# A change to a kernel

A Trainium2 kernel in raw Bass. Each change is traced through the code before it is run; then its result is given, and at the end why.

## The inputs

The reference program's inputs, by name, type and shape:

~~~text
L0_attn_query: float32 [16, 256, 128]
L0_attn_key: float32 [2, 256, 128]
L0_attn_value: float32 [2, 256, 128]
L0_attn_in_proj_weight: float32 [384, 128]
L0_attn_out_proj_weight: float32 [128, 128]
L0_ffn_router_w: float32 [8, 128]
L0_ffn_expert_fc: float32 [8, 128, 512]
L0_ffn_expert_proj: float32 [8, 128, 512]
L1_attn_key_in: float32 [8, 256, 128]
L1_attn_value: float32 [8, 256, 128]
L1_attn_qkv_w: float32 [384, 128]
L1_attn_qkv_b: float32 [384]
L1_attn_off_w: float32 [32, 128]
L1_attn_lin2_w: float32 [1, 32]
L1_attn_lin2_b: float32 [1]
L1_ffn_gate_w: float32 [8, 128]
L1_ffn_ln_w: float32 [128]
L1_ffn_ln_b: float32 [128]
L1_ffn_fc1s: float32 [8, 512, 128]
L1_ffn_b1s: float32 [8, 512]
L1_ffn_fc2s: float32 [8, 128, 512]
L1_ffn_b2s: float32 [8, 128]
~~~

## The kernel

This version passes the check below. Parts that the changes do not touch are left out, as marked.

~~~python
import concourse.bass as bass
from concourse import mybir
from contextlib import ExitStack
f32 = mybir.dt.float32
bf16 = mybir.dt.bfloat16
i32 = mybir.dt.int32
ALU = mybir.AluOpType
ACT = mybir.ActivationFunctionType
AX = mybir.AxisListType
D = 128
T = 256
NTOK = 4096
NB = NTOK // T
NT = NTOK // 128
H0 = 16
DH0 = D // H0
BIG = 1e30
# ... lines 18 to 30 left out
class Steps:
    def __init__(self, eng, sem, seq, total):
        self.eng, self.sem, self.base, self.total, self.done = eng, sem, seq.n * total, total, 0
    def __call__(self, ins):
        self.done += 1
        assert self.done <= self.total
        ins.then_inc(self.sem, 1)
        self.eng.wait_ge(self.sem, self.base + self.done)
def hold(A, eng):
    eng.sem_inc(A["held"], 1)
def attention0(nc, A, xT_in, x1d, qkd, wqkvT, woT, wo_cols, routerT, logits, preload, NB=NB):
    ctx = ExitStack()
    with ctx:
        def sb(name, shape, dt=f32):
            return ctx.enter_context(nc.sbuf_tensor("a0_" + name, shape, dt))
        def sem(name):
            A["a0_sems"].append(ctx.enter_context(nc.semaphore("a0_" + name)))
            return A["a0_sems"][-1]
        ident, identb = A["ident"], A["identb"]
# ... lines 50 to 81 left out
        w_in, wq_scaled, centred, consts = sem("w_in"), sem("wq_scaled"), sem("centred"), sem("consts")
        filled, ks_set, va_set = sem("filled"), sem("ks_set"), sem("va_set")
        x_in = [sem(f"x_in{c}") for c in range(len(CHUNKS))]
        hml_out = [sem(f"hml_out{p}") for p in range(2)]
        stack_in = [sem(f"stack_in{q}") for q in range(NQ)]
        rows_in = [sem(f"rows_in{q}") for q in range(NQ)]
        x1_out = [sem(f"x1_out{p}") for p in range(2)]
        (qk_ps, qk_high, qk_rest, qk_mid, qk_low, v_ps, v_sb, a_ps, a_max, m_step, ms_sb, mT_ps, mT_sb, s_ps, probs, masked,
         pv_done, o_sb, otr_ps, rc_sb, on_sb, onT_ps, onT_sb, y_ps, st_sb, mv_sb, ve_sb, rs_sb, nr_sb, x1_sb, lg_sb, pre_ps,
         pre_sb) = (sem(n) for n in (
# ... lines 92 to 108 left out
        place = {(sem_.num, unit): n for n, (sem_, unit) in enumerate(taken)}
# ... lines 110 to 117 left out
        def _(sp):
            for c, (lo, hi) in enumerate(CHUNKS):
                sp.dma_start(xT[:, T * lo:T * hi], xT_in[:, T * lo:T * hi]).then_inc(x_in[c], 16)
# ... lines 121 to 165 left out
        def _(pool):
# ... lines 167 to 170 left out
            g.memset(A["below"][:], 1.0).then_inc(filled, 1)
            pool.wait_ge(filled, 1)
            g.affine_select(out=identb[:], in_=identb[:], pattern=[[-1, 128]], compare_op=ALU.not_equal, fill=1.0,
                            base=0, channel_multiplier=1)
            g.affine_select(out=maskA[:], in_=maskA[:], pattern=[[0, 2], [-1, 128]], compare_op=ALU.is_ge,
                            fill=-BIG, base=0, channel_multiplier=1)
            g.affine_select(out=ident[:], in_=ident[:], pattern=[[-1, 128]], compare_op=ALU.not_equal, fill=1.0,
                            base=0, channel_multiplier=1).then_inc(consts, 1)
            g.affine_select(out=A["below"][:], in_=A["below"][:], pattern=[[1, 128]], compare_op=ALU.is_gt,
                            fill=0.0, base=0, channel_multiplier=-1)
# ... lines 181 to 183 left out
            g.memset(A["onesb"][:], 1.0).then_inc(A["consts"], 1)
            def causal(b, u):
                pool.wait_ge(probs, HP * b + u + 1)
                diagonal = pr[u][:].rearrange("p x (k e) q -> p (x k) e q", e=2)[:, :, 0, :]
                g.affine_select(out=diagonal, in_=diagonal, pattern=[[0, 4], [1, 128]], compare_op=ALU.is_ge,
                                fill=0.0, base=0, channel_multiplier=-1).then_inc(masked, 1)
# ... lines 190 to 211 left out
        def _(pe):
            mm = nc.tensor.matmul
            pe.wait_ge(w_in, 64)
            pe.wait_ge(consts, 1)
# ... lines 216 to 349 left out
        def _(act):
# ... lines 351 to 353 left out
            def router_weights():
# ... lines 355 to 359 left out
                act.wait_ge(consts, 1)
                a.copy(idr[:, 0:D], ident[:]).then_inc(pre_sb, 1)
# ... lines 362 to 414 left out
        def _(dve):
# ... lines 416 to 426 left out
            dve.wait_ge(consts, 1)
            v.tensor_scalar(centre[:], ident[:], 1.0 / D, None, ALU.subtract).then_inc(centred, 1)
# ... lines 429 to 437 left out
            for i in STEPS:
                V, P, B, F = batch(i + 1), batch(i + 3), batch(i), batch(i - 1)
                for s in range(HP):
                    m = max_unit(i, s)
                    if m:
# ... lines 443 to 445 left out
                        v.tensor_reduce(mx[b % 2][:, :, u, :], psR[:, r:r + 2, 0:384].rearrange("p x (k c) -> p x k c", c=128),
                                        AX.X, ALU.max).then_inc(a_max, 1)
# ... lines 448 to 455 left out
                    if s == 3 and V is not None:
# ... lines 457 to 464 left out
                        v.tensor_tensor(z[:, :, 1], w[:, :, :, 0:2], z[:, :, 0], ALU.subtract).then_inc(ms_sb, 1)
                    if s == 3 and F is not None:
                        normalise(F, 1)
                    if s == 5 and F is not None:
# ... lines 469 to 481 left out
                        v.tensor_scalar(ve[:], mv[:, :, 1:2], EPS, None, ALU.add).then_inc(ve_sb, 1)
E8 = 8
NS = NTOK // 128 + E8
F0 = 512
def rank_tokens(nc, pe, ps, ones, below, hot, done, start_wait=None):
    mm = nc.tensor.matmul
    for t in range(NT):
        n = NT - t
        src = hot[:, t, :].unsqueeze(1).broadcast_to([128, n, E8])
        last = mm(ps[:, t + 1:NT + 1, :], ones[:], src, start=(t == 0), stop=True, skip_group_check=True)
    mm(ps[:, 0:NT, :], below[:], hot[:], start=False, stop=True, skip_group_check=True).then_inc(done, 1)
def route0(nc, A, x1d, xs, logits, slot, tile_expert, early):
    ctx = ExitStack()
    with ctx:
        def sb(name, shape, dt=f32):
            return ctx.enter_context(nc.sbuf_tensor("r0_" + name, shape, dt))
        def sem(name):
            return ctx.enter_context(nc.semaphore("r0_" + name))
        top = sb("top", [128, NT, 1])
        same = sb("same", [128, NT, E8])
        first = sb("first", [128, NT, 1])
        hot = sb("hot", [128, NT, E8], bf16)
        eid = sb("eid", [128, NT, E8])
        tid = sb("tid", [128, NS, E8])
        cnt = sb("cnt", [128, E8], i32)
        tiles = sb("tiles", [128, E8])
        ends = sb("ends", [128, E8])
        base = sb("base", [128, 1, E8])
        place = sb("place", [128, NT, E8])
# ... lines 511 to 514 left out
        ps = ctx.enter_context(nc.psum_tensor("r0_ps", [128, 512], f32))
        rank = ps[:, 0:(NT + 1) * E8].rearrange("p (t e) -> p t e", e=E8)
        iotas, step, hot_sb, ranked, slots_sb, x_in, scattered = (
            sem(n) for n in ("iotas", "step", "hot_sb", "ranked", "slots_sb", "x_in", "scattered"))
# ... lines 519 to 524 left out
        def _(pool):
# ... lines 526 to 528 left out
            g.iota(eid[:], pattern=[[0, NT], [1, E8]], base=-E8, channel_multiplier=0,
                   allow_small_or_imprecise_dtypes=True)
            g.iota(tid[:], pattern=[[1, NS], [0, E8]], base=0, channel_multiplier=0,
                   allow_small_or_imprecise_dtypes=True).then_inc(iotas, 1)
# ... lines 533 to 540 left out
        def _(pe):
            pe.wait_ge(hot_sb, 1)
            rank_tokens(nc, pe, rank, A["onesb"], A["below"], hot, ranked)
        @block.vector
        def _(dve):
            v = nc.vector
            n = [0]
            def link(ins):
                n[0] += 1
                ins.then_inc(step, 1)
                dve.wait_ge(step, n[0])
            full = [128, NT, E8]
            link(v.tensor_reduce(top[:], logits[:], AX.X, ALU.max))
            link(v.tensor_tensor(same[:], logits[:], top[:].broadcast_to(full), ALU.is_equal))
            dve.wait_ge(iotas, 1)
            link(v.scalar_tensor_tensor(same[:], same[:], -float(E8), eid[:], ALU.mult, ALU.add))
            link(v.tensor_reduce(first[:], same[:], AX.X, ALU.min))
            v.scalar_tensor_tensor(hot[:], eid[:], -float(E8), first[:].broadcast_to(full), ALU.add,
                                   ALU.is_equal).then_inc(hot_sb, 1)
            dve.wait_ge(hot_sb, 1)
            dve.wait_ge(ranked, 1)
# ... lines 562 to 573 left out
def experts0(nc, A, xs, ys, fc, pj, tile_expert):
    ctx = ExitStack()
    with ctx:
        def sb(name, shape, dt=f32):
            return ctx.enter_context(nc.sbuf_tensor("e0_" + name, shape, dt))
        def sem(name):
            return ctx.enter_context(nc.semaphore("e0_" + name))
# ... lines 581 to 589 left out
        x_in = [sem(f"x_in{q}") for q in range(4)]
        y_out = [sem(f"y_out{q}") for q in range(4)]
        xT_ps, xT_sb, w1_sb, h_ps, relu_sb, h_sb, y_ps, y_sb = (
            sem(n) for n in ("xT_ps", "xT_sb", "w1_sb", "h_ps", "relu_sb", "h_sb", "y_ps", "y_sb"))
# ... lines 594 to 619 left out
        def _(pool):
            def body(s):
# ... lines 622 to 624 left out
                nc.gpsimd.tensor_copy(w1[s.q][:], fc[:, bass.ds(e, 1), :].rearrange("p o f -> p (o f)")).then_inc(w1_sb, 1)
            tiles(pool, body)
        @block.tensor
        def _(pe):
            mm = nc.tensor.matmul
            def transpose(s):
# ... lines 631 to 633 left out
                nc.tensor.transpose(psX[s.p][:, 0:128], xt[s.q][:], A["ident"][:]).then_inc(xT_ps, 1)
# ... lines 635 to 698 left out
        def _(dve):
            def body(s):
# ... lines 701 to 704 left out
                nc.vector.tensor_tensor(hT[s.p][:].rearrange("p c t -> p (c t)"), r, r, ALU.mult).then_inc(h_sb, 1)
# ... lines 706 to 711 left out
def attention1(nc, A, x1d, ys, slot, wqkvT, qkvb_col, qkvb_row, off, lin2T, lin2b, gateT, x3d, acc, logits, NB=NB):
    ctx = ExitStack()
    with ctx:
        def sb(name, shape, dt=f32):
            return ctx.enter_context(nc.sbuf_tensor("a1_" + name, shape, dt))
        def sem(name):
            return ctx.enter_context(nc.semaphore("a1_" + name))
        ident, identb = A["ident"], A["identb"]
# ... lines 720 to 726 left out
        nb = sb("nb", [128, 1])
# ... lines 728 to 761 left out
        psZ = ctx.enter_context(nc.psum_tensor("a1_psZ", [128, 512], f32))
        w_in, consts, consts_step, bias_sb = sem("w_in"), sem("consts"), sem("consts_step"), sem("bias_sb")
        x1_in = [sem(f"x1_in{p}") for p in range(2)]
        y_in = [sem(f"y_in{p}") for p in range(2)]
        x3_out = [sem(f"x3_out{p}") for p in range(2)]
        (weff_ps, weff_sb, ix_sb, z_sb, n_step, var2, r2_step, rstd2, x2_sb, x2T_ps, x2T_sb, r2T_sb, qk_ps, qk_sb, v_ps, v_sb,
         z_ps, th_sb, dx_step, mask_sb, a_ps, a_max, shift_sb, s_ps, probs, pv_done, o_sb, otr_ps, f_step, att_sb, y3_sb,
         var3, r3_step, rstd3, x3_sb, twice_sb, x3T_ps, x3T_sb, g_ps, g_sb, n3_step) = (
            sem(n) for n in "weff_ps weff_sb ix_sb z_sb n_step var2 r2_step rstd2 x2_sb x2T_ps x2T_sb r2T_sb qk_ps qk_sb v_ps v_sb "
# ... lines 771 to 778 left out
        def _(sp):
            for dst, src in ((wq, wqkvT), (bcol, qkvb_col), (wof, off), (wl, lin2T), (wg, gateT), (brow, qkvb_row)):
                sp.dma_start(dst[:], src).then_inc(w_in, 16)
            sp.dma_start(nb[:], lin2b.broadcast_to([128, 1])).then_inc(w_in, 16)
# ... lines 783 to 799 left out
        def _(pool):
            g = nc.gpsimd
            g.iota(dif[:, 0:T], pattern=[[1, T]], base=0, channel_multiplier=-1, allow_small_or_imprecise_dtypes=True)
            g.iota(dif[:, T:W1], pattern=[[1, 128]], base=0, channel_multiplier=-1,
                   allow_small_or_imprecise_dtypes=True)
            for i, w in enumerate(WINDOWS):
                g.memset(win[:, :, i], float(w) + half)
# ... lines 807 to 810 left out
            g.affine_select(out=dif[:, 0:T], in_=dif[:, 0:T], pattern=[[1, T]], compare_op=ALU.is_ge, fill=FAR,
                            base=0, channel_multiplier=-1)
            g.affine_select(out=dif[:, T:W1], in_=dif[:, T:W1], pattern=[[1, 128]], compare_op=ALU.is_ge, fill=FAR,
                            base=0, channel_multiplier=-1).then_inc(consts, 1)
            def scale_and_shift(ve, mv, rs, nr, step, b, done):
                g.tensor_tensor(rs[:], ve[:], A["mhalf"][:, 0:2], ALU.pow).then_inc(step, 1)
                pool.wait_ge(step, b + 1)
                for t in range(2):
                    ins = g.tensor_scalar(nr[:, t, :], mv[:, t, 0:1], -1.0, rs[:, t, :], ALU.mult, ALU.mult)
                ins.then_inc(done, 1)
            for i in STEPS:
                L, N, P, C, F, G = stages(i)
                if N is not None:
# ... lines 824 to 827 left out
                    g.tensor_tensor(z[N % 2][:], x1t[N % 2][:], yg[N % 2][:], ALU.add).then_inc(z_sb, 1)
                if L is not None:
# ... lines 830 to 833 left out
                    for t in range(2):
                        pool.indirect_dma_start(yg[L % 2][:, t, :], None, ys, bass.IndirectOffsetOnAxis(
# ... lines 836 to 847 left out
        def _(pe):
            mm = nc.tensor.matmul
            pe.wait_ge(w_in, 16 * 7)
            pe.wait_ge(consts, 1)
            mm(psZ[:, 0:1], wof[:], wl[:], start=True, stop=True, tile_position=(0, 0)).then_inc(weff_ps, 1)
            pe.wait_ge(weff_sb, 1)
            def rows(h):
                return slice(32 * h, 32 * h + 32)
            def scores_for_max(b):
                pe.wait_ge(mask_sb, b + 1)
# ... lines 858 to 869 left out
            def scores(b):
                pe.wait_ge(a_max, b + 1)
                for h in range(H1):
                    pe.wait_ge(shift_sb, H1 * b + h + 1)
                    for c in range(3):
                        cols = slice(128 * c, 128 * c + 128)
# ... lines 876 to 898 left out
            def tr2(ps, src):
                for t in range(2):
                    last = nc.tensor.transpose(ps[:, 128 * t:128 * t + 128], src[:, t, :], ident[:])
                return last
            for i in STEPS:
# ... lines 904 to 925 left out
                if G is not None:
# ... lines 927 to 929 left out
                    for t in range(2):
                        last = mm(psZ[:, 64 + E8 * t:64 + E8 * t + E8], x3T[:, 128 * t:128 * t + 128], wg[:], start=True,
                                  stop=True)
                    last.then_inc(g_ps, 1)
                if P is not None:
                    if G is None and P >= 3:
                        pe.wait_ge(g_sb, P - 3)
                    for t in range(2):
                        last = mm(psZ[:, t:t + 1], r2T[:, 128 * t:128 * t + 128], weff[:], start=True, stop=True)
                    last.then_inc(z_ps, 1)
                if F is not None:
# ... lines 941 to 943 left out
                    for t in range(2):
                        for hp in range(2):
                            last = nc.tensor.transpose(psM[:, 256 * t + 128 * hp:256 * t + 128 * hp + 128],
                                                       oT[:, T * hp + 128 * t:T * hp + 128 * t + 128], ident[:])
                    last.then_inc(otr_ps, 1)
                if C is not None:
                    scores(C)
# ... lines 951 to 958 left out
        def _(act):
# ... lines 960 to 962 left out
            a.mul(nbh[:], nb[:], 0.5).then_inc(bias_sb, 1)
            act.wait_ge(weff_ps, 1)
            a.copy(weff[:], psZ[:, 0:1]).then_inc(weff_sb, 1)
# ... lines 966 to 968 left out
            for i in STEPS:
# ... lines 970 to 987 left out
                if P is not None:
# ... lines 989 to 996 left out
                    a.activation(th[:, :, 0], psZ[:, 0:2], ACT.Tanh, bias=nbh[:], scale=0.5).then_inc(th_sb, 1)
                if G is not None:
                    act.wait_ge(g_ps, G + 1)
                    a.copy(logits[:, 2 * G:2 * G + 2, :], psZ[:, 64:80].rearrange("p (t e) -> p t e", e=E8)).then_inc(g_sb, 1)
# ... lines 1001 to 1032 left out
        def _(dve):
            v = nc.vector
            def norm(b, src, st, mv, ve, step, var):
                for t in range(2):
                    ins = v.bn_stats(st[:, t, :], src[:, t, :])
                ins.then_inc(step, 1)
                dve.wait_ge(step, 2 * b + 1)
                for t in range(2):
                    ins = v.bn_aggr(mv[:, t, :], st[:, t, :])
                ins.then_inc(step, 1)
                dve.wait_ge(step, 2 * b + 2)
                v.tensor_scalar(ve[:], mv[:, :, 1:2], EPS, None, ALU.add).then_inc(var, 1)
            dve.wait_ge(consts, 1)
            for i in STEPS:
                L, N, P, C, F, G = stages(i)
                if C is not None:
                    dve.wait_ge(a_ps, C + 1)
                    if C >= 1:
                        dve.wait_ge(shift_sb, H1 * C)
                    v.tensor_reduce(nm[:, 0, :], psS[:, :, 0:T], AX.X, ALU.max, negate=True)
                    v.tensor_reduce(nm[:, 1, :], psS[:, :, T:W1], AX.X, ALU.max, negate=True).then_inc(a_max, 1)
                    dve.wait_ge(a_max, C + 1)
                    if C >= 1:
                        dve.wait_ge(s_ps, C)
                    for h in range(H1):
                        v.tensor_scalar(mb[:, h, 0:T], mk[:, h, 0:T], nm[:, 0, h:h + 1], None, ALU.add)
                        v.tensor_scalar(mb[:, h, T:W1], mk[:, h, T:W1], nm[:, 1, h:h + 1], None, ALU.add
                                        ).then_inc(shift_sb, 1)
                if F is not None:
                    dve.wait_ge(otr_ps, F + 1)
                    o = psM[:].rearrange("p (t h r) -> p t h r", t=2, r=64)
                    v.reciprocal(rc[:], o[:, :, :, DH1]).then_inc(f_step, 1)
                    dve.wait_ge(f_step, F + 1)
                    v.tensor_tensor(att[:].rearrange("p t (h d) -> p t h d", d=DH1), o[:, :, :, 0:DH1],
                                    rc[:].unsqueeze(3).broadcast_to([128, 2, H1, DH1]), ALU.mult).then_inc(att_sb, 1)
                    dve.wait_ge(att_sb, F + 1)
                    if F >= 2:
                        dve.wait_ge(x3_sb, F - 1)
                    v.tensor_tensor(y3[F % 2][:], att[:], x2[F % 4][:], ALU.add).then_inc(y3_sb, 1)
                    dve.wait_ge(y3_sb, F + 1)
                    if F >= 1:
                        dve.wait_ge(rstd3, F)
                    norm(F, y3[F % 2], st3, mv3, ve3, n3_step, var3)
                if P is not None:
                    dve.wait_ge(th_sb, P + 1)
                    if P >= 1:
                        dve.wait_ge(mask_sb, P)
                        dve.wait_ge(shift_sb, H1 * P)
                    v.scalar_tensor_tensor(dxh[:], th[:].broadcast_to([128, 2, H1]), float(half), win[:],
                                           ALU.mult, ALU.add).then_inc(dx_step, 1)
                    dve.wait_ge(dx_step, P + 1)
                    for h in range(H1):
                        for t, cols in ((0, slice(0, T)), (1, slice(T, W1))):
                            ins = v.tensor_scalar(mk[:, h, cols], dif[:, cols], dxh[:, t, h:h + 1], -BIG,
                                                  ALU.is_gt, ALU.mult)
                    ins.then_inc(mask_sb, 1)
                if N is not None:
                    dve.wait_ge(z_sb, N + 1)
                    if N >= 1:
                        dve.wait_ge(rstd2, N)
                    norm(N, z[N % 2], st, mv, ve, n_step, var2)
CAP = NTOK // E8
SEG = 128 // E8
# ... lines 1096 to 1101 stand in the diff
        def sem(name):
            return ctx.enter_context(nc.semaphore("c1_" + name))
        def psum(name):
            return ctx.enter_context(nc.psum_tensor("c1_" + name, [128, 512], f32))
        full = [128, NT, E8]
        red = sb("red", [128, NT, 1])
        pb = sb("pb", full)
# ... lines 1109 to 1140 stand in the diff
            sp.dma_start(scored.rearrange("(t p) e -> p t e", p=128), pb[:]).then_inc(pb_out, 16)
            sp.wait_ge(pb_out, 16)
# ... lines 1143 to 1166 stand in the diff
            nc.scalar.activation(pb[:], pb[:], ACT.Exp).then_inc(p_exp, 1)
        @block.tensor
        def _(pe):
            mm = nc.tensor.matmul
            pe.wait_ge(x_sb, 1)
            for u in range(2):
# ... lines 1173 to 1200 stand in the diff
            n = [0]
            def link(ins):
                n[0] += 1
                ins.then_inc(step, 1)
                dve.wait_ge(step, n[0])
            link(v.tensor_reduce(red[:], logits[:], AX.X, ALU.max))
            link(v.tensor_tensor(pb[:], logits[:], red[:].broadcast_to(full), ALU.subtract))
            dve.wait_ge(p_exp, 1)
            link(v.tensor_reduce(red[:], pb[:], AX.X, ALU.add))
            link(v.reciprocal(red[:], red[:]))
# ... lines 1211 to 1279 stand in the diff
    C = CAP // 128
    with ctx:
        def sb(name, shape, dt=f32):
            return ctx.enter_context(nc.sbuf_tensor("e1_" + name, shape, dt))
        def sem(name):
            return ctx.enter_context(nc.semaphore("e1_" + name))
        def psum(name):
            return ctx.enter_context(nc.psum_tensor("e1_" + name, [128, 512], f32))
        lw, lb = sb("lw", [D, 1]), sb("lb", [D, 1])
        w1 = [sb(f"w1{p}", [D, F1]) for p in range(2)]
        w2 = [sb(f"w2{p}", [128, 4, D]) for p in range(2)]
        b1 = [sb(f"b1{p}", [128, 4]) for p in range(2)]
        b2 = [sb(f"b2{p}", [1, D]) for p in range(2)]
        ixg = [sb(f"ixg{p}", [128, C], i32) for p in range(2)]
        ixa = [sb(f"ixa{p}", [128, C], i32) for p in range(2)]
        xg = [sb(f"xg{p}", [128, C, R]) for p in range(2)]
        gate = sb("gate", [128, E8 * C])
        st, mv = sb("st", [128, C, 6]), sb("mv", [128, C, 2])
        ve, rs = sb("ve", [128, C, 1]), sb("rs", [128, C, 1])
        yn = [sb(f"yn{p}", [128, C, D]) for p in range(2)]
        yT = [sb(f"yT{p}", [D, CAP]) for p in range(2)]
        hT = [sb(f"hT{p}", [128, 4, CAP]) for p in range(2)]
        ot = [sb(f"ot{p}", [128, C, D]) for p in range(2)]
        psX, psH, psY = psum("psX"), [psum(f"psH{c}") for c in range(4)], [psum(f"psY{p}") for p in range(2)]
        c_in = sem("c_in")
        w_in = [sem(f"w_in{p}") for p in range(2)]
        x_in = [sem(f"x_in{p}") for p in range(2)]
        added = [sem(f"added{p}") for p in range(2)]
        ixg_sb, ixa_sb, step, var, rstd, yn_sb, x_ps, yT_sb, h_ps, h_sb, y_ps, o_sb = (
            sem(n) for n in "ixg_sb ixa_sb step var rstd yn_sb x_ps yT_sb h_ps h_sb y_ps o_sb".split())
        block = ctx.enter_context(nc.Block())
        def iterations(eng, body, last=True):
            body(None, Seq(0, 0))
            body(Seq(0, 0), Seq(0, 1))
            body(Seq(0, 1), Seq(0, 2))
            with eng.Fori(1, E8 // 2 - 1) as j:
                for k in range(2):
                    body(Seq(j, k), Seq(j, k + 1))
            body(Seq(0, E8 - 2), Seq(0, E8 - 1))
            body(Seq(0, E8 - 1), None)
        @block.sync
        def _(sp):
            sp.dma_start(lw[:], lnw).then_inc(c_in, 16)
            sp.dma_start(lb[:], lnb).then_inc(c_in, 16)
            def body(s, n):
                if n:
                    if later(n):
# ... lines 1327 to 1331 left out
        def _(pool):
            def gather(m):
# ... lines 1334 to 1336 left out
                nc.gpsimd.tensor_copy(ixg[m.p][:], ids[:, bass.ds(C * m.n, C)]).then_inc(ixg_sb, 1)
                pool.wait_ge(ixg_sb, m.n + 1)
                hold(A, pool)
                for a in range(C):
                    pool.indirect_dma_start(xg[m.p][:, a, :], None, tab,
                                            bass.IndirectOffsetOnAxis(ap=ixg[m.p][:, a:a + 1], axis=0)
                                            ).then_inc(x_in[m.p], 16)
            def body(s, n, g):
# ... lines 1345 to 1349 left out
                if s:
                    if later(s):
                        pool.wait_ge(added[s.p], 16 * C * s.half)
                    nc.gpsimd.tensor_copy(ixa[s.p][:], ids[:, bass.ds(C * s.n, C)]).then_inc(ixa_sb, 1)
# ... lines 1354 to 1358 left out
                    hold(A, pool)
                    for a in range(C):
                        pool.indirect_dma_start(acc, bass.IndirectOffsetOnAxis(ap=ixa[s.p][:, a:a + 1], axis=0),
                                                ot[s.p][:, a, :], None, compute_op=ALU.add).then_inc(added[s.p], 16)
# ... lines 1363 to 1367 left out
        def _(dve):
            v = nc.vector
            def body(s, n):
                if n:
# ... lines 1372 to 1374 left out
                    stp = Steps(dve, step, n, 2)
# ... lines 1376 to 1378 left out
                    hold(A, dve)
# ... lines 1380 to 1382 left out
                    v.tensor_scalar(ve[:], mv[:, :, 1:2], EPS, None, ALU.add).then_inc(var, 1)
# ... lines 1384 to 1386 left out
                    v.tensor_copy(gate[:, bass.ds(C * n.n, C)], xg[n.p][:, :, bass.ds(n.n + D, 1)].rearrange("p a o -> p (a o)"))
                    for a in range(C):
                        ins = v.tensor_scalar(yn[n.p][:, a, :], xg[n.p][:, a, 0:D], mv[:, a, 0:1], rs[:, a, :],
                                              ALU.subtract, ALU.mult)
                    ins.then_inc(yn_sb, 1)
                if s:
# ... lines 1393 to 1395 left out
                    for a in range(C):
                        ins = v.tensor_scalar(ot[s.p][:, a, :], psY[s.p][:, D * a:D * a + D],
                                              gate[:, bass.ds(C * s.n + a, 1)], None, ALU.mult)
# ... lines 1399 to 1401 left out
            with dve.Fori(1, E8 // 2 - 1) as j:
# ... lines 1403 to 1427 left out
        def _(pe):
            mm = nc.tensor.matmul
            def body(s, n):
# ... lines 1431 to 1438 left out
                if n:
# ... lines 1440 to 1442 left out
                    for a in range(C):
                        last = nc.tensor.transpose(psX[:, 128 * a:128 * a + 128], yn[n.p][:, a, :], A["ident"][:])
# ... lines 1445 to 1456 left out
def finish(nc, A, acc, out):
# ... lines 1458 to 1460 left out
    with ctx:
        def sb(name, shape, dt=f32):
            return ctx.enter_context(nc.sbuf_tensor("fn_" + name, shape, dt))
        def sem(name):
            return ctx.enter_context(nc.semaphore("fn_" + name))
# ... lines 1466 to 1469 left out
        x_in = [sem(f"x_in{g}") for g in range(NG)]
        stored, st_sb, mv_sb, ve_sb, rs_sb, nr_sb, o_sb = (
            sem(n) for n in "stored st_sb mv_sb ve_sb rs_sb nr_sb o_sb".split())
# ... lines 1473 to 1497 left out
        def _(dve):
            v = nc.vector
            def moments(g):
# ... lines 1501 to 1509 left out
                v.tensor_scalar(ve[:, g, :], mv[:, g, :, 1], EPS, None, ALU.add).then_inc(ve_sb, 1)
            def shift(g):
                dve.wait_ge(rs_sb, g + 1)
                v.scalar_tensor_tensor(nr[:, g, :], mv[:, g, :, 0], -1.0, rs[:, g, :], ALU.mult, ALU.mult).then_inc(nr_sb, 1)
# ... lines 1514 to 1518 left out
def build(nc, xT, qkv0, wo0, wo0c, router, fc, pj, qkv1, b1col, b1row, off, lin2, lin2b, gate, lnw, lnb, fc1, b1s, fc2, b2s, out):
    ctx = ExitStack()
    with ctx:
        def sb(name, shape, dt=f32):
            return ctx.enter_context(nc.sbuf_tensor(name, shape, dt))
        def sem(name):
            return ctx.enter_context(nc.semaphore(name))
        def dram(name, shape, dt=f32):
            return nc.dram_tensor(name, shape, dt).ap()
        A = {"ident": sb("ident", [128, 128]), "identb": sb("identb", [128, 128], bf16),
             "mhalf": sb("mhalf", [128, 8, 1]), "ones": sb("ones", [128, 128]), "zero": sb("zero", [128, D]),
             "onesb": sb("onesb", [128, 128], bf16), "below": sb("below", [128, 128], bf16),
             "held": sem("held"), "a0_sems": []}
        fcs, pjs = sb("fcs", [D, E8, F0]), sb("pjs", [128, E8, 4, D])
        logits = sb("logits", [128, NT, E8])
        slot, tile_expert = sb("slot", [128, NT], i32), sb("tile_expert", [128, NS], i32)
        ids = sb("ids", [128, E8 * (CAP // 128)], i32)
        x1d = dram("x1d", [NTOK, D])
        qkd = [dram(f"qkd{p}", [2, 3, D, T], bf16) for p in range(2)]
        xs, ys = dram("xs", [NS * 128, D]), dram("ys", [NS * 128, D])
        tab, acc = dram("tab", [NTOK, D + E8]), dram("acc", [NTOK, D])
        early, consts = sem("early"), sem("consts")
        def preload(sp):
            sp.wait_ge(consts, 1)
            sp.dma_start(xs.rearrange("(s p) d -> p s d", p=128),
                         A["zero"][:].unsqueeze(1).broadcast_to([128, NS, D])).then_inc(early, 16)
            sp.dma_start(fcs[:], fc).then_inc(early, 16)
            sp.dma_start(pjs[:], pj).then_inc(early, 16)
        A["consts"] = consts
# ... lines 1548 to 1551 left out
        choose1(nc, A, logits, tab[:, D:D + E8], ids)
        experts1(nc, A, tab, acc, ids, fc1, b1s, fc2, b2s, lnw, lnb)
        finish(nc, A, acc, out)
def kernel(**inputs):
# ... lines 1556 to 1565 left out
    arrays = {
        "xT": a("L0_attn_query").reshape(NTOK, D).T,
# ... lines 1568 to 1590 left out
    out = nc.dram_tensor("out_x", (NTOK, D), f32, kind="ExternalOutput").ap()
# ... lines 1592 to 1594 left out
~~~

## The check

Each version is built for the chip and then run in the instruction-level simulator with its race detector on. The run must end, and the outputs must be finite and agree with the reference within bounds. A version can fail by a data race, a semaphore race, a deadlock, NaN or inf, wrong values, a read of memory that it has not written, or a refusal by the build. The simulator fills memory that was never written with NaN and refuses most reads of bytes that still belong to an earlier tile. The race detector takes semaphore waits and drains, with what follows from them, as order. Queue order serves between TensorE's matmuls and transposes, except in the row-tile case below; on another engine it does not order a compute instruction's write after an earlier compute instruction's read, whatever the distance. It also counts as data races, when nothing orders them, two engines on one PSUM bank and 32-partition quadrant, reads included; two matmuls from different row tiles of one tiling mode into one bank and quadrant; and two Pool instructions in which different Q7 cores both read or both write the same 16 partitions, the cores being counted from each operand's start partition. A wait on an engine's compute instruction covers its earlier compute instructions. Most reads of SBUF or PSUM bytes last written under another tensor's name are refused, padding included.

## Change 1, to the kernel above

~~~diff
--- before.py
+++ after.py
@@ -1096,6 +1096,11 @@
 F1 = 4 * D
 def choose1(nc, A, logits, scored, ids):
     ctx = ExitStack()
+    f16 = mybir.dt.float16
+    BITS, WAYS = 30, 3
+    ROUNDS = BITS // 2
+    NM, NN, HALFTOK = 16, 32, NTOK // 2
+    CHUNK = 8
     with ctx:
         def sb(name, shape, dt=f32):
             return ctx.enter_context(nc.sbuf_tensor("c1_" + name, shape, dt))
@@ -1109,32 +1114,37 @@
         byx = sb("byx", [128, 2, E8, SEG])
         sc = sb("sc", [128, T])
         ge = sb("ge", [128, T], bf16)
-        cnt = sb("cnt", [128, 1])
-        group = sb("group", [128, 128])
+        cnt = sb("cnt", [128, WAYS], bf16)
+        group = sb("group", [128, 128], bf16)
         lead = sb("lead", [128, E8])
-        thr, cand, flag = sb("thr", [128, 1], i32), sb("cand", [128, 1], i32), sb("flag", [128, 1], i32)
-        bit, thrf = sb("bit", [128, 1], i32), sb("thrf", [128, 1])
-        thrrow = sb("thrrow", [128, 1, E8])
-        gt, eq = sb("gt", full, bf16), sb("eq", full, bf16)
-        need = sb("need", [128, 1, E8])
-        eqr = sb("eqr", full)
-        okk, sel, pos, posi, posh = sb("okk", full), sb("sel", full), sb("pos", full), sb("posi", full, i32), sb("posh", full)
-        lo = sb("lo", full)
-        it4 = sb("it4", [128, NT * E8, 4])
-        tokp, tokt = sb("tokp", [128, 1]), sb("tokt", [128, NT, E8 * 4])
-        hot4 = sb("hot4", [128, NT * E8, 4])
-        val = sb("val", [128, NT, E8, 2, 4], bf16)
-        lane = sb("lane", [128, 128], bf16)
-        NHOT, GRP = 16, 8
-        hot = sb("hot", [128, NHOT, 128], bf16)
-        idf = sb("idf", [128, E8, 4])
-        psT, psC, psE, psG, psI = psum("psT"), psum("psC"), psum("psE"), psum("psG"), psum("psI")
-        (iotas, step, p_sb, p_exp, x_sb, t_ps, c_sb, c_ps, thr_sb, row_ps, mask_sb, ranked, val_sb, hot_sb, hot_used,
-         t_step, pb_out, lanes) = (sem(n) for n in "iotas step p_sb p_exp x_sb t_ps c_sb c_ps thr_sb row_ps mask_sb "
-                           "ranked val_sb hot_sb hot_used t_step pb_out lanes".split())
+        bits = sb("bits", [128, ROUNDS, WAYS], i32)
+        cand = sb("cand", [128, WAYS], i32)
+        best = [sb(f"best{p}", [128, 1 + WAYS]) for p in range(2)]
+        thrrow = sb("thrrow", [128, E8, 1])
+        hot = sb("hot", [128, 2, E8, NT], bf16)
+        first = sb("first", [128, 2 * E8 * NT])
+        upto = sb("upto", [128, 2 * E8 * NT])
+        notbelow = sb("notbelow", [128, 128], bf16)
+        rank = sb("rank", [128, 2, E8, NT])
+        need = sb("need", [128, E8, 1])
+        low, okk, sel = sb("low", [128, E8, NT]), sb("okk", [128, E8, NT]), sb("sel", [128, E8, NT])
+        pos1 = sb("pos1", full)
+        posi, mi, ni = sb("posi", full, i32), sb("mi", full, i32), sb("ni", full, i32)
+        m16, n16 = sb("m16", full, f16), sb("n16", full, f16)
+        iotam, iotan = sb("iotam", [128, NM, E8], f16), sb("iotan", [128, NN, E8], f16)
+        token = sb("token", [128, NT, NM * E8], f16)
+        hotm, weighted = sb("hotm", [128, NT, NM, E8], f16), sb("weighted", [128, NT, NM * E8], f16)
+        hotn = sb("hotn", [128, NT, NN, E8], f16)
+        group8 = sb("group8", [128, 128])
+        place = sb("place", [128, 8, 128], f16)
+        own = sb("own", [128, 1, E8])
+        lists = sb("lists", [128, NN, E8], f16)
+        psT, psC, psE, psG, psI, psZ = (psum(n) for n in "psT psC psE psG psI psZ".split())
+        (filled, consts, consts_late, step, p_sb, p_exp, x_sb, t_ps, sc_sb, cand_sb, c_sb, c_ps, kept, thr_sb, row_ps, mask_sb,
+         ranked, hot_sb, list_ps, list_sb, ids_ps, pb_out, own_sb) = (sem(n) for n in
+            "filled consts consts_late step p_sb p_exp x_sb t_ps sc_sb cand_sb c_sb c_ps kept thr_sb row_ps mask_sb "
+            "ranked hot_sb list_ps list_sb ids_ps pb_out own_sb".split())
         block = ctx.enter_context(nc.Block())
-        BITS = 30
-        STEP = 6
         @block.sync
         def _(sp):
             sp.wait_ge(p_sb, 1)
@@ -1143,24 +1153,42 @@
         @block.gpsimd
         def _(pool):
             g = nc.gpsimd
-            g.memset(group[:], 1.0)
-            g.memset(lead[:], 1.0)
-            g.iota(it4[:], pattern=[[0, NT * E8], [1, 4]], base=0, channel_multiplier=0,
-                   allow_small_or_imprecise_dtypes=True)
-            g.iota(tokp[:], pattern=[[0, 1]], base=0, channel_multiplier=1, allow_small_or_imprecise_dtypes=True)
-            g.iota(tokt[:], pattern=[[1, NT], [0, E8 * 4]], base=0, channel_multiplier=0,
-                   allow_small_or_imprecise_dtypes=True)
-            g.iota(lane[:], pattern=[[1, 128]], base=0, channel_multiplier=0,
-                   allow_small_or_imprecise_dtypes=True).then_inc(lanes, 1)
-            pool.wait_ge(lanes, 1)
-            gv = group[:].rearrange("p (e s) -> p e s", s=SEG)
-            g.affine_select(out=gv, in_=gv, pattern=[[-SEG, E8], [0, SEG]], compare_op=ALU.is_ge, fill=0.0,
+            for r in range(ROUNDS):
+                for j in range(WAYS):
+                    ins = g.memset(bits[:, r, j:j + 1], (j + 1) << (BITS - 2 - 2 * r))
+                if r == 0:
+                    g.memset(group[:], 1.0)
+                    g.memset(lead[:], 1.0).then_inc(filled, 1)
+                    pool.wait_ge(filled, 1)
+                    gv = group[:].rearrange("p (e s) -> p e s", s=SEG)
+                    g.affine_select(out=gv, in_=gv, pattern=[[-SEG, E8], [0, SEG]], compare_op=ALU.is_ge, fill=0.0,
+                                    base=0, channel_multiplier=1).then_inc(filled, 1)
+                    pool.wait_ge(filled, 2)
+                    g.affine_select(out=gv, in_=gv, pattern=[[SEG, E8], [0, SEG]], compare_op=ALU.is_ge, fill=0.0,
+                                    base=SEG - 1, channel_multiplier=-1).then_inc(consts, 1)
+            ins.then_inc(consts, 1)
+            g.affine_select(out=lead[:], in_=lead[:], pattern=[[-SEG, E8]], compare_op=ALU.is_equal, fill=0.0,
                             base=0, channel_multiplier=1)
-            g.affine_select(out=lead[:], in_=lead[:], pattern=[[-SEG, E8]], compare_op=ALU.is_equal, fill=0.0,
-                            base=0, channel_multiplier=1).then_inc(lanes, 1)
-            pool.wait_ge(lanes, 2)
-            g.affine_select(out=gv, in_=gv, pattern=[[SEG, E8], [0, SEG]], compare_op=ALU.is_ge, fill=0.0,
-                            base=SEG - 1, channel_multiplier=-1).then_inc(iotas, 1)
+            g.memset(first[:], 1.0)
+            g.memset(group8[:], 1.0).then_inc(filled, 1)
+            pool.wait_ge(filled, 3)
+            g.memset(first[:].rearrange("p (r t) -> p r t", t=NT)[:, :, 0:1], 0.0)
+            gv = group8[:].rearrange("p (e s) -> p e s", s=8)
+            g.affine_select(out=gv, in_=gv, pattern=[[-8, NM], [0, 8]], compare_op=ALU.is_ge, fill=0.0,
+                            base=0, channel_multiplier=1).then_inc(filled, 1)
+            pool.wait_ge(filled, 4)
+            g.affine_select(out=gv, in_=gv, pattern=[[8, NM], [0, 8]], compare_op=ALU.is_ge, fill=0.0,
+                            base=7, channel_multiplier=-1)
+            g.memset(place[:], 0.0)
+            g.iota(iotam[:], pattern=[[1, NM], [0, E8]], base=0, channel_multiplier=0, allow_small_or_imprecise_dtypes=True)
+            g.iota(iotan[:], pattern=[[1, NN], [0, E8]], base=0, channel_multiplier=0, allow_small_or_imprecise_dtypes=True)
+            g.iota(token[:], pattern=[[128, NT], [0, NM * E8]], base=-HALFTOK, channel_multiplier=1,
+                   allow_small_or_imprecise_dtypes=True).then_inc(filled, 1)
+            pool.wait_ge(filled, 5)
+            for n in range(8):
+                ins = g.tensor_copy(place[:, n].rearrange("p (m k) -> p m k", k=8)[:, :, n],
+                                    group8[:].rearrange("p (m k) -> p m k", k=8)[:, :, n])
+            ins.then_inc(consts_late, 1)
         @block.scalar
         def _(act):
             act.wait_ge(step, 2)
@@ -1173,28 +1201,28 @@
                 last = nc.tensor.transpose(psT[:, 128 * u:128 * u + 128],
                                            byx[:, u].rearrange("p e s -> p (e s)"), A["ident"][:])
             last.then_inc(t_ps, 1)
-            pe.wait_ge(iotas, 1)
-            with pe.Fori(0, BITS // STEP) as j:
-                for k in range(STEP):
-                    pe.wait_ge(c_sb, STEP * j + k + 1)
-                    mm(psC[:, 0:1], group[:], cnt[:], start=True, stop=True).then_inc(c_ps, 1)
+            pe.wait_ge(consts, 1)
+            for r in range(ROUNDS):
+                pe.wait_ge(c_sb, r + 1)
+                mm(psC[:, 0:WAYS], group[:], cnt[:], start=True, stop=True).then_inc(c_ps, 1)
             pe.wait_ge(thr_sb, 1)
-            mm(psC[:, 8:16], thrf[:].broadcast_to([128, 128]), lead[:], start=True, stop=True).then_inc(row_ps, 1)
+            pe.wait_ge(consts_late, 1)
+            mm(psC[:, 8:16], best[ROUNDS % 2][:, 0:1].broadcast_to([128, 128]), lead[:], start=True, stop=True).then_inc(row_ps, 1)
             pe.wait_ge(mask_sb, 1)
-            rank_tokens(nc, pe, psE[:, 0:(NT + 1) * E8].rearrange("p (t e) -> p t e", e=E8), A["onesb"], A["below"], eq, ranked)
-            rank_tokens(nc, pe, psG[:, 0:(NT + 1) * E8].rearrange("p (t e) -> p t e", e=E8), A["onesb"], A["below"], gt, ranked)
-            pe.wait_ge(val_sb, 1)
-            def place(e):
-                for t in range(NT):
-                    if t % GRP == 0:
-                        pe.wait_ge(hot_sb, (NT // GRP) * e + t // GRP + 1)
-                    last = mm(psI[:, bass.ds(8 * e, 8)], hot[:, t % NHOT, :], val[:, t, bass.ds(e, 1)].rearrange("p o c a -> p (o c a)"),
-                       start=(t == 0), stop=(t == NT - 1))
-                    if t % GRP == GRP - 1:
-                        last.then_inc(hot_used, 1)
-            place(0)
-            with pe.Fori(1, E8) as e:
-                place(e)
+            h = hot[:].rearrange("p m e t -> p (m e t)")
+            mm(psE[:], A["onesb"][:], h, start=True, stop=True).then_inc(ranked, 1)
+            mm(psG[:], notbelow[:], h, start=True, stop=True).then_inc(ranked, 1)
+            for t in range(NT):
+                if t % CHUNK == 0:
+                    pe.wait_ge(hot_sb, t // CHUNK + 1)
+                last = mm(psI[:, 0:NN * E8], weighted[:, t, :], hotn[:, t].rearrange("p n e -> p (n e)"),
+                          start=(t == 0), stop=(t == NT - 1))
+            last.then_inc(list_ps, 1)
+            pe.wait_ge(list_sb, 1)
+            for n in range(8):
+                last = mm(psZ[:, 0:32], place[:, n], lists[:, 4 * n:4 * n + 4, :].rearrange("p n e -> p (n e)"),
+                          start=(n == 0), stop=(n == 7))
+            last.then_inc(ids_ps, 1)
         @block.vector
         def _(dve):
             v = nc.vector
@@ -1211,69 +1239,76 @@
             v.tensor_tensor(pb[:], pb[:], red[:].broadcast_to(full), ALU.mult).then_inc(p_sb, 1)
             dve.wait_ge(p_sb, 1)
             v.tensor_copy(byx[:], pb[:].rearrange("p (s u) e -> p u e s", u=2)).then_inc(x_sb, 1)
+            v.memset(best[0][:, 0:1], 0.0)
+            v.tensor_tensor(notbelow[:], A["below"][:], A["onesb"][:], ALU.subtract)
+            v.tensor_reduce(own[:, 0, :], A["ident"][:].rearrange("p (m e) -> p e m", e=E8), AX.X, ALU.add).then_inc(own_sb, 1)
+            dve.wait_ge(consts, 2)
+            v.tensor_copy(cand[:], bits[:, 0, :]).then_inc(cand_sb, 1)
             dve.wait_ge(t_ps, 1)
-            v.tensor_copy(sc[:], psT[:, 0:T])
-            v.memset(thr[:], 0)
-            link(v.memset(bit[:], 1 << (BITS - 1)))
-            with dve.Fori(0, BITS // STEP) as j:
-                for k in range(STEP):
-                    i = STEP * j + k
-                    v.tensor_tensor(cand[:], thr[:], bit[:], ALU.bitwise_or).then_inc(t_step, 1)
-                    dve.wait_ge(t_step, 3 * i + 1)
-                    v.tensor_scalar(ge[:], sc[:], cand[:].bitcast(f32), 0.0, ALU.is_ge, ALU.add, accum_out=cnt[:]
-                                    ).then_inc(c_sb, 1)
-                    v.tensor_scalar(bit[:], bit[:], 1, None, ALU.logical_shift_right)
-                    dve.wait_ge(c_ps, i + 1)
-                    v.tensor_scalar(flag[:], psC[:, 0:1], CAP - 0.5, None, ALU.is_gt).then_inc(t_step, 1)
-                    dve.wait_ge(t_step, 3 * i + 2)
-                    hold(A, dve)
-                    v.copy_predicated(thr[:], flag[:], cand[:]).then_inc(t_step, 1)
-                    dve.wait_ge(t_step, 3 * i + 3)
-            v.tensor_copy(thrf[:], thr[:].bitcast(f32)).then_inc(thr_sb, 1)
+            v.tensor_copy(sc[:], psT[:, 0:T]).then_inc(sc_sb, 1)
+            dve.wait_ge(sc_sb, 1)
+            for r in range(ROUNDS):
+                old, new = best[r % 2], best[(r + 1) % 2]
+                dve.wait_ge(cand_sb, r + 1)
+                for j in range(WAYS):
+                    ins = v.tensor_scalar(ge[:], sc[:], cand[:, j:j + 1].bitcast(f32), 0.0, ALU.is_ge, ALU.add,
+                                          accum_out=cnt[:, j:j + 1])
+                ins.then_inc(c_sb, 1)
+                dve.wait_ge(c_ps, r + 1)
+                v.scalar_tensor_tensor(old[:, 1:1 + WAYS], psC[:, 0:WAYS], CAP - 0.5, cand[:].bitcast(f32), ALU.is_gt, ALU.mult
+                                       ).then_inc(kept, 1)
+                dve.wait_ge(kept, 2 * r + 1)
+                if r == ROUNDS - 1:
+                    v.tensor_reduce(new[:, 0:1], old[:], AX.X, ALU.max).then_inc(thr_sb, 1)
+                    break
+                v.tensor_reduce(new[:, 0:1], old[:], AX.X, ALU.max).then_inc(kept, 1)
+                dve.wait_ge(kept, 2 * r + 2)
+                v.tensor_tensor(cand[:], new[:, 0:1].bitcast(i32).broadcast_to([128, WAYS]), bits[:, r + 1, :],
+                                ALU.bitwise_or).then_inc(cand_sb, 1)
             dve.wait_ge(row_ps, 1)
-            link(v.tensor_copy(thrrow[:, 0, :], psC[:, 8:16]))
-            v.tensor_tensor(gt[:], pb[:], thrrow[:].broadcast_to(full), ALU.is_gt)
-            v.tensor_tensor(eq[:], pb[:], thrrow[:].broadcast_to(full), ALU.is_equal).then_inc(mask_sb, 1)
+            link(v.tensor_copy(thrrow[:, :, 0], psC[:, 8:16]))
+            wide = [128, E8, NT]
+            scores = pb[:].rearrange("p t e -> p e t")
+            v.tensor_tensor(hot[:, 0], scores, thrrow[:].broadcast_to(wide), ALU.is_gt)
+            v.tensor_tensor(hot[:, 1], scores, thrrow[:].broadcast_to(wide), ALU.is_equal).then_inc(mask_sb, 1)
+            dve.wait_ge(consts_late, 1)
             dve.wait_ge(mask_sb, 1)
+            dve.wait_ge(ranked, 1)
+            link(v.tensor_tensor_scan(upto[:], first[:], psE[:], 0.0, ALU.mult, ALU.add))
+            v.tensor_scalar(need[:], upto[:].rearrange("p (r t) -> p r t", t=NT)[:, 0:E8, NT - 1:NT], -1.0, float(CAP),
+                            ALU.mult, ALU.add)
             dve.wait_ge(ranked, 2)
-            rank_eq = psE[:, 0:(NT + 1) * E8].rearrange("p (t e) -> p t e", e=E8)
-            rank_gt = psG[:, 0:(NT + 1) * E8].rearrange("p (t e) -> p t e", e=E8)
-            v.tensor_copy(eqr[:], rank_eq[:, 0:NT, :])
-            link(v.tensor_scalar(need[:], rank_gt[:, NT:NT + 1, :], -1.0, float(CAP), ALU.mult, ALU.add))
-            nb = need[:].broadcast_to(full)
-            link(v.tensor_tensor(okk[:], eqr[:], nb, ALU.is_lt))
-            link(v.tensor_tensor(okk[:], okk[:], eq[:], ALU.mult))
-            v.tensor_tensor(sel[:], okk[:], gt[:], ALU.add)
-            link(v.tensor_tensor(eqr[:], eqr[:], nb, ALU.min))
-            link(v.tensor_tensor(pos[:], eqr[:], rank_gt[:, 0:NT, :], ALU.add))
-            link(v.scalar_tensor_tensor(pos[:], pos[:], 1.0, sel[:], ALU.add, ALU.mult))
-            link(v.tensor_scalar(pos[:], pos[:], 1.0, None, ALU.subtract))
-            link(v.tensor_copy(posi[:], pos[:]))
-            link(v.tensor_scalar(posi[:], posi[:], 7, None, ALU.arith_shift_right))
-            link(v.tensor_copy(posh[:], posi[:]))
-            v.scalar_tensor_tensor(lo[:], posh[:], -128.0, pos[:], ALU.mult, ALU.add)
-            dve.wait_ge(iotas, 1)
-            link(v.tensor_tensor(hot4[:], it4[:], posh[:].rearrange("p t e -> p (t e)").unsqueeze(2)
-                                 .broadcast_to([128, NT * E8, 4]), ALU.is_equal))
-            h4 = hot4[:].rearrange("p (t e) a -> p t e a", e=E8)
-            v.tensor_scalar(val[:, :, :, 0, :], h4, tokp[:], None, ALU.mult)
-            v.tensor_tensor(val[:, :, :, 1, :], h4, tokt[:].rearrange("p t (e a) -> p t e a", a=4), ALU.mult
-                            ).then_inc(val_sb, 1)
-            dve.wait_ge(val_sb, 1)
-            def hots(e, first):
-                for t in range(NT):
-                    if t % GRP == 0 and (not first or t >= NHOT):
-                        dve.wait_ge(hot_used, (NT // GRP) * e + (t - NHOT) // GRP + 1)
-                    last = v.tensor_scalar(hot[:, t % NHOT, :], lane[:], lo[:, t, bass.ds(e, 1)], None, ALU.is_equal)
-                    if t % GRP == GRP - 1:
-                        last.then_inc(hot_sb, 1)
-            hots(0, True)
-            with dve.Fori(1, E8) as e:
-                hots(e, False)
-            dve.wait_ge(hot_used, NT // GRP * E8)
-            i4 = psI[:, 0:8 * E8].rearrange("p (e c a) -> p e c a", c=2, a=4)
-            link(v.tensor_scalar(idf[:], i4[:, :, 1, :], 128.0, None, ALU.mult))
-            v.tensor_tensor(ids[:].rearrange("p (e a) -> p e a", a=4), idf[:], i4[:, :, 0, :], ALU.add)
+            link(v.tensor_tensor(rank[:].rearrange("p m e t -> p (m e t)"), psG[:], upto[:], ALU.add))
+            nb = need[:].broadcast_to(wide)
+            v.tensor_tensor(low[:], rank[:, 1], nb, ALU.min)
+            link(v.tensor_tensor(okk[:], rank[:, 1], nb, ALU.is_lt))
+            v.tensor_tensor(okk[:], okk[:], hot[:, 1], ALU.mult)
+            link(v.tensor_tensor(low[:], low[:], rank[:, 0], ALU.add))
+            link(v.tensor_tensor(sel[:], okk[:], hot[:, 0], ALU.add))
+            link(v.scalar_tensor_tensor(pos1[:].rearrange("p t e -> p e t"), low[:], 1.0, sel[:], ALU.add, ALU.mult))
+            link(v.tensor_scalar(posi[:], pos1[:], 1.0, None, ALU.subtract))
+            v.tensor_scalar(mi[:], posi[:], 5, None, ALU.arith_shift_right)
+            link(v.tensor_scalar(ni[:], posi[:], NN - 1, None, ALU.bitwise_and))
+            v.tensor_copy(m16[:], mi[:])
+            link(v.tensor_copy(n16[:], ni[:]))
+            for c in range(NT // CHUNK):
+                ts = slice(CHUNK * c, CHUNK * c + CHUNK)
+                fullm, fulln = [128, CHUNK, NM, E8], [128, CHUNK, NN, E8]
+                v.tensor_tensor(hotm[:, ts], iotam[:].unsqueeze(1).broadcast_to(fullm),
+                                m16[:, ts].unsqueeze(2).broadcast_to(fullm), ALU.is_equal).then_inc(step, 1)
+                v.tensor_tensor(hotn[:, ts], iotan[:].unsqueeze(1).broadcast_to(fulln),
+                                n16[:, ts].unsqueeze(2).broadcast_to(fulln), ALU.is_equal)
+                n[0] += 1
+                dve.wait_ge(step, n[0])
+                v.tensor_tensor(weighted[:, ts], hotm[:, ts].rearrange("p t m e -> p t (m e)"), token[:, ts], ALU.mult
+                                ).then_inc(hot_sb, 1)
+            dve.wait_ge(list_ps, 1)
+            dve.wait_ge(own_sb, 1)
+            v.tensor_tensor(lists[:], psI[:, 0:NN * E8].rearrange("p (n e) -> p n e", e=E8), own[:].broadcast_to([128, NN, E8]),
+                            ALU.mult).then_inc(list_sb, 1)
+            dve.wait_ge(ids_ps, 1)
+            v.tensor_scalar(ids[:].rearrange("p (e a) -> p a e", a=CAP // 128), psZ[:, 0:32].rearrange("p (a e) -> p a e", e=E8),
+                            float(HALFTOK), None, ALU.add)
 def experts1(nc, A, tab, acc, ids, fc1T, b1c, fc2T, b2r, lnw, lnb):
     ctx = ExitStack()
     R = D + E8
~~~

### Trace

1. The diff, hunk by hunk, all in `choose1`.
- Hunk 1 adds BITS=30, WAYS=3, ROUNDS=15, NM=16, NN=32, HALFTOK=2048, CHUNK=8.
- Hunk 2 makes `cnt` bf16 [128,3] and `group` bf16, adds buffers, a sixth bank `psZ` and a new semaphore list.
- Hunk 3, Pool: fills `bits`, `group`, `lead`, `first`, `group8`, `place` and three iotas; `filled`, `consts`, `consts_late`.
- Hunk 4, TensorE: rounds into `psC`, ranks into `psE` and `psG`, lists into `psI` and `psZ`.
- Hunk 5, VectorE: three-way threshold search, scan, one-hot chunks, `ids`.

2. Space. PSUM holds six banks of eight. The large SBUF buffers per partition are `token`, `hotm`, `weighted` at 8 KiB each and `hotn` at 16 KiB; `it4`, `hot4`, `tokt`, `val`, `hot` (4 KiB each) go. With `fcs` and `pjs` at 16 KiB each, the limit is far off.

3. Pool order. The `group` and `lead` memsets precede the `filled` 1 increment, which Pool waits on. The first select raises it to 2, waited before the second select. `first` and `group8` are covered by `filled` 3, the first `group8` select by 4. The second `group8` select, `place` and the iotas come before `filled` 5, which is waited before the copies. Every increment of `filled` has its wait before the next one. The eight copies write disjoint columns m*8+n, and all operands start at partition 0, so each core keeps its own partitions. `consts_late` sits on the last Pool instruction and covers `lead`.

4. `consts` is incremented twice with no wait between: by the second `group` select (1) and by the last `bits` memset (2). Can TensorE's `pe.wait_ge(consts, 1)` be met by the wrong increment? Both come from Pool's queue, and the check states that a wait on an engine's compute instruction covers its earlier compute instructions, so either increment implies the select. TensorE also waits on `c_sb` 1, which follows `dve.wait_ge(consts, 2)`, so `group` is ordered a second way.

5. The search loop, semaphores. Round 0: `cand_sb` 1 from the copy of `bits[:, 0, :]`, `c_sb` 1, `c_ps` 1, `kept` 1 and 2, `cand_sb` 2. Round 7: `cand_sb` 8, `kept` 15 and 16. Round 14: `kept` 29, then `thr_sb`, and `best[15 % 2]` = `best[1]` is the `new` of round 14, which TensorE reads. The matmul of round r+1 waits on `c_sb` r+2, which follows the `kept` wait on the last `psC` read, so the bank has one engine at a time. `cand` is rewritten after `kept` 2r+2, which covers its readers. `best[0][:, 0:1]` is set before the `cand_sb` 1 increment; columns 1 to 3 of `old` are written before the reduce under `kept` 2r+1.

6. Do the three `tensor_scalar` instructions of a round race on `ge`? The lines are `for j in range(WAYS): ins = v.tensor_scalar(ge[:], sc[:], cand[:, j:j + 1]..., accum_out=cnt[:, j:j + 1])`, with the only increment after the loop. All three write the same bytes `ge[:]` on VectorE with no wait between them. The old loop had `t_step` waits between successive writes of `ge`; those waits are removed. The Trainium skill, "PSUM — Partial Sum Buffer", gives VectorE's queue as strict FIFO, but that is issue order. The check lists waits and drains as order, and queue order for TensorE only. For other engines it names write after read outright, and grants nothing for write after write. Nobody reads `ge`, so the values are unharmed, but two writes to one address stand unordered in round 0.

7. Is a bf16 `accum_out` allowed? `cnt` was f32 and is now bf16, to pair with bf16 `group` in the matmul. Counts per partition reach at most T = 256, exact in bf16. The Trainium skill, "DVE: scalar operands, raw-bit mode, write accounting and state across instructions", says only that accumulator reads reject int32. A build check on low-precision accumulation could refuse this operand; no printed line shows such a check, so this stays open as a risk.

8. Search values. Round r tries multiples 1, 2, 3 of 1 << (28 − 2r), or-ed into the best so far, and the last round uses shift 0. The largest first candidate, 3 << 28, is a positive finite float. Failed candidates multiply to 0 and the max keeps the old best. Early patterns such as 1 << 28 are normal floats, and later ones carry the high bits.

9. Ranks. `psE` holds column counts per (mask, expert, tile), 512 columns, one bank. `first` resets the scan at t = 0, so `upto` is an inclusive prefix. `notbelow` = below − ones is −1 where the source partition is at or past the output partition, so `psG` + `upto` is the exclusive rank. `need` = 512 − the total of the greater-than mask, rows 0 to 7. It is read after the `link` on `rank`, which covers it. `notbelow` precedes the `own_sb` and `mask_sb` increments.

10. VectorE neighbours after the scan. `low` (min) is covered by the link on `okk`. The in-place `okk` multiply follows that link and is covered by the link on `low`. `sel`, `pos1`, `posi` are linked. `mi` is covered by the `ni` link, `m16` by the `n16` link. In each chunk `hotm` raises `step` and is waited before `weighted`; `hot_sb` on `weighted` covers `hotn`. Chunks 0 to 3 match TensorE's waits 1 to 4 at t = 0, 8, 16, 24.

11. Lists. Unselected tokens have position −1, so m = −1 matches no iota value. `token` spans −2048 to 2047, exact in f16. `psI[(m,e),(n,e')]` masked by `own` keeps e = e'. `place[:, n]` sends row group m to output partition 8m+n, so each `psZ` cell receives one token, and adding 2048 restores the index. Each expert gets 128 × 4 slots. `psI` and `psZ` are read after `list_ps` and `ids_ps`, and both groups open with `start`.

12. Weighing. Semaphore counts agree, no cycle appears, every new buffer is written before its first read, and the arithmetic holds. Two points remain. The bf16 accumulator output would be met first, at build, but rests on unseen builder behaviour. The three writes to `ge[:]` are printed, occur in round 0 on every schedule, and no wait closes them. The forecast is a data race on `ge`, with a pass possible if same-engine write after write counts as ordered.

Verdict before the run: it fails with a data race (chance of passing: 36 in 100).

### Result

The version failed with a data race.

~~~text
RaceCondition: Single-core race (core 0)
WRITE(c1_ge) without proper synchronization with prior op WRITE(c1_ge) which is DVE instruction #944, but this WRITE is only synchronized with DVE instructions through #943.
Prior Instruction I-9784 : DVE TensorScalarPtr wait:S[c1_cand_sb]>=1 out=[dt.bfloat16@c1_ge_set:[[256, 128], [1, 256]], dt.bfloat16@c1_cnt_set:[[3, 128], [1, 1]]] in=[dt.float32@c1_sc_set:[[256, 128], [1, 256]], dt.float32@c1_cand_set:[[3, 128], [1, 1]], 0] op0=AluOpType.is_ge reverse0=False op1=AluOpType.add reverse1=False apply_transpose=False is_tensor_scalar_addr=False is_scalar_tensor_tensor=False is_tensor_tensor_scan=False negate_second_output=False 
Current Instruction I-9785 : DVE TensorScalarPtr out=[dt.bfloat16@c1_ge_set:[[256, 128], [1, 256]], dt.bfloat16@c1_cnt_set+1:[[3, 128], [1, 1]]] in=[dt.float32@c1_sc_set:[[256, 128], [1, 256]], dt.float32@c1_cand_set+1:[[3, 128], [1, 1]], 0] op0=AluOpType.is_ge reverse0=False op1=AluOpType.add reverse1=False apply_transpose=False is_tensor_scalar_addr=False is_scalar_tensor_tensor=False is_tensor_tensor_scan=False negate_second_output=False 
~~~

## Why change 1 failed

Another version passed the same check. Against the failing version:

~~~diff
--- before.py
+++ after.py
@@ -1113,7 +1113,7 @@
         pb = sb("pb", full)
         byx = sb("byx", [128, 2, E8, SEG])
         sc = sb("sc", [128, T])
-        ge = sb("ge", [128, T], bf16)
+        ge = sb("ge", [128, WAYS, T], bf16)
         cnt = sb("cnt", [128, WAYS], bf16)
         group = sb("group", [128, 128], bf16)
         lead = sb("lead", [128, E8])
@@ -1251,7 +1251,7 @@
                 old, new = best[r % 2], best[(r + 1) % 2]
                 dve.wait_ge(cand_sb, r + 1)
                 for j in range(WAYS):
-                    ins = v.tensor_scalar(ge[:], sc[:], cand[:, j:j + 1].bitcast(f32), 0.0, ALU.is_ge, ALU.add,
+                    ins = v.tensor_scalar(ge[:, j, :], sc[:], cand[:, j:j + 1].bitcast(f32), 0.0, ALU.is_ge, ALU.add,
                                           accum_out=cnt[:, j:j + 1])
                 ins.then_inc(c_sb, 1)
                 dve.wait_ge(c_ps, r + 1)
~~~

The search loop issues `v.tensor_scalar(ge[:], sc[:], cand[:, j:j + 1].bitcast(f32), ..., accum_out=cnt[:, j:j + 1])` three times per round, and only the last carries an increment. The message names the first two: I-9784 waits on `c1_cand_sb>=1` and writes `c1_ge_set`; I-9785 has no wait and writes the same 128 × 256 bf16 elements, with `cnt` and `cand` moved by +1.

The deciding rule comes from the check: between compute instructions waits and drains, with what follows from them, give order, and queue order by itself counts only between TensorE's matmuls and transposes, except in the row-tile case. The message applies this to a write after a write on VectorE. In the passing kernel each write of `ge` was followed by `dve.wait_ge(t_step, 3 * i + 2)`, a wait on a later VectorE instruction, before the next write.

The repair declares `ge` as `[128, WAYS, T]` and writes `ge[:, j, :]`, so the three writes of a round are disjoint. Across rounds `dve.wait_ge(cand_sb, r + 1)` waits on a later VectorE instruction and covers the previous round's writes. The overlap is removed outright.

No printed line reads `ge`; the result leaves through `accum_out` into separate columns of `cnt`, so whichever write lands last changes no output and only the checker objects (not run on a chip).

The trace in hindsight. Step 6 decided it, naming the three writes of `ge[:]` in round 0 and the lost `t_step` waits; the message reports the first two of them.

The result settles two doubts. A same-engine write after write on VectorE counts as unordered, which step 12 left open. The bf16 `accum_out` of step 7 was a guess at unseen builder behaviour: the message shows `dt.bfloat16@c1_cnt_set` running, and the passing version keeps it. That version also keeps the two increments of `consts` from step 4, so the checker accepts them. Step 2's "far off" rested on a total that was not formed, but the passing version, whose `ge` is three times as large, was built.

To carry over. When a loop issues several VectorE instructions for their `accum_out` alone, check the main output too: a shared scratch destination written twice with no wait or explicit drain between is reported as a race, even if nothing reads it. Give each instruction its own slice, and confirm that a wait separates one round from the next.
